# Two graph-attention layers and a graph convolution over sorted edges

A Trainium2 kernel in raw Bass, and a series of changes to it. Each change is traced through the code, then its result is given.

The kernel sorts the edges into slots grouped by node block, then alternates node stages with three passes over the edges. In `stage1` to `stage3` each step handles seven node blocks, with buffers such as `e_in`, `e_out` and `x_buf` split into two halves that alternate by step. The sync queue issues the plain loads and stores, Pool gathers rows through the five-slot `idx_ring` and adds residuals, and the tensor, scalar and vector engines do the matmuls, copies and elementwise work. Semaphores order everything: many compute counts are compared through `done` and `freed` with a credit of 8, and each stage DMA adds 16 to its count. The helper `alone` makes the queue wait for the earlier steps' DMAs on a semaphore before it issues the next step's on it.

## The inputs

The reference program's inputs, by name, type and shape:

~~~text
x: float32 [12500, 256]
src: int32 [200000]
dst: int32 [200000]
edge_weight: float32 [200000]
L0_gnn_W_P_w: float32 [256, 128]
L0_gnn_W_P_b: float32 [128]
L0_gnn_W_pos: float32 [1, 128]
L0_gnn_q1: float32 [128, 128]
L0_gnn_k1: float32 [128, 128]
L0_gnn_v1: float32 [128, 128]
L0_gnn_ln1_s: float32 [128]
L0_gnn_ln1_b: float32 [128]
L0_gnn_q2: float32 [128, 128]
L0_gnn_k2: float32 [128, 128]
L0_gnn_v2: float32 [128, 128]
L0_gnn_ln2_s: float32 [128]
L0_gnn_ln2_b: float32 [128]
L0_gnn_inv_w: float32 [128, 256]
L0_gnn_inv_b: float32 [256]
L1_gnn_w_nbr: float32 [256, 256]
L1_gnn_w_own: float32 [256, 256]
L1_gnn_bias: float32 [256]
~~~

## The kernel

This version passes the check below. Parts that the changes do not touch are left out, as marked.

~~~python
import concourse.bass as bass
from concourse import mybir
from contextlib import ExitStack
P = 128
FP32 = mybir.dt.float32
BF16 = mybir.dt.bfloat16
I32 = mybir.dt.int32
U32 = mybir.dt.uint32
I16 = mybir.dt.int16
ALU = mybir.AluOpType
ACT = mybir.ActivationFunctionType
AX = mybir.AxisListType
BLOCKS = 7
TILES = 4
GROUPS = 20
RING = 5
HOTS = 4
CREDIT = 8
COLS = 8
def cdiv(a, b):
    return -(-a // b)
def done(n):
    return n + (1 + CREDIT)
def freed(n, slots):
    return n + (1 + CREDIT - slots)
def gnn_kernel(nc, x, src, dst, edge_weight, W_P_w, W_P_b, W_pos, q1, k1, v1, ln1_s, ln1_b,
               q2, k2, v2, ln2_s, ln2_b, inv_w, inv_b, w_nbr, w_own, bias, out):
    N, F = x.shape
    E = src.shape[0]
    D = q1.shape[0]
    H = 8
    HD = D // H
    MSG = D + H
    NB = cdiv(N, P)
    LAST = N - (NB - 1) * P
    KB = NB + 1
    KC = cdiv(KB, 2) * 2
    C = cdiv(cdiv(E + P, P), 2 * COLS) * 2 * COLS
    STEPS = C // COLS // 2
    NT = cdiv(cdiv(C * P + KB * (P - 1), P), TILES * GROUPS) * TILES * GROUPS
    GRID = cdiv(NT, P)
    NODE_STEPS = NB // BLOCKS
    EDGE_STEPS = NT // (TILES * GROUPS)
    EPS = 1e-5
    CHUNK = P * 3
    assert NB % (2 * BLOCKS) == 0 and D == P and F == 2 * P and STEPS <= NB
    ctx = ExitStack()
    with ctx:
        def sb(name, shape, dt=FP32):
            return ctx.enter_context(nc.sbuf_tensor(name, shape, dt))
        def sem(name):
            return ctx.enter_context(nc.semaphore(name))
        def dram(name, shape, dt=FP32):
            return nc.dram_tensor(name, shape, dt, kind="Internal").ap()
# ... lines 55 to 97 left out
        RINGW = RING * TILES * F
        GW = TILES * P
# ... lines 100 to 112 left out
        def pair(o, width):
            return work[:, o:o + 2 * BLOCKS * width].rearrange("p (a b f) -> p a b f", a=2, f=width)
        W = 2 * BLOCKS * D
# ... lines 116 to 184 left out
        pb = [ctx.enter_context(nc.psum_tensor(f"pb{n}", [P, 512], FP32)) for n in range(4)]
        pw = [ctx.enter_context(nc.psum_tensor(f"pw{n}", [P, 2, 512], FP32)) for n in range(2)]
        hotT_ps = [pb[n][:, 0:GW // 2].bitcast(BF16) for n in range(2)]
        def pw4(n):
            return pw[n][:, :, :].rearrange("p a (b c) -> p (a b) c", b=2)
        s_const = sem("s_const")
        s_id16 = sem("s_id16")
        s_past = sem("s_past")
        s_w = sem("s_w")
        IN = 16 * (3 * ((E // C >= 16) + (E // C % 16 > 0) + (E % C > 0)) + 1 + (E % C > 0))
        s_big = [sem(f"s_big{k}") for k in range(2)]
        def names(tag, *what):
            return {w: sem(f"{tag}_{w}") for w in what}
        SCATTER = ("link", "empty_ms", "empty", "brow", "row", "base", "chain", "conv", "pos", "rec", "out0", "out1")
        src_sort = names("src_sort", "keys", "in", "edges", "cnt", "sums", "loaded", "gidx", *SCATTER)
        dst_sort = names("dst_sort", "in", "sums", *SCATTER)
        order = names("order", "edges", "link", "cnt", "sums", "brow", "row", "chunk", "rows", "node0",
                      "turned", "lanes", "slots", "loaded", "gidx")
        s_flag = sem("s_flag")
        sorts = [src_sort, order]
        node_sems = [
            names("n0", "link", "x", "bn", "sqrt", "rs", "h", "hT_ps", "hT", "mm", "emb", "eT_ps", "eT", "qkv",
                  "kv", "out_e", "out_kv"),
            names("n1", "e", "sum", "res", "bn", "sqrt", "ln", "y", "eT_ps", "eT", "qkv", "kv", "out_e", "out_kv"),
            names("n2", "x", "e", "sum", "res", "bn", "sqrt", "ln", "y", "eT_ps", "eT", "mm", "x1", "bn2", "sqrt2",
                  "rs2", "h", "out_x", "out_h"),
            names("n3", "c", "x", "e", "bias", "hT_ps", "hT", "mm", "o", "out")]
        s_idx = [sem(f"s_idx{r}") for r in range(RING)]
        s_rows = [sem(f"s_rows{r}") for r in range(RING)]
        def idx_in(which, i, g):
            return 16 * (i * (GROUPS // RING) + (g // RING + 1 + which * EDGE_STEPS * (GROUPS // RING)))
        def rows_in(which, i, g):
            return 16 * TILES * (i * (GROUPS // RING) + (g // RING + 1 + which * EDGE_STEPS * (GROUPS // RING)))
# ... lines 218 to 220 left out
        CLEARS = (1, NODE_STEPS, NODE_STEPS + 1)
        def stored(eng, which):
            s = node_sems[which]
            for k in (("out_e", "out_kv"), ("out_e", "out_kv"), ("out_x", "out_h"))[which]:
                eng.wait_ge(s[k], 16 * (NB if which == 0 else NODE_STEPS))
        block = ctx.enter_context(nc.Block())
        def tile_blocks(engine, n):
            _, values = nc.values_load_multi_w_load_instructions(
                blk_row[0:1, bass.ds(n * TILES, TILES)], engines=[engine], min_val=0, max_val=KB - 1,
                skip_runtime_bounds_check_because="the sort caps each at the last block")
            return values
        def unordered(engine):
            _, values = nc.values_load_multi_w_load_instructions(
                flag[0:1, 0:1], engines=[engine], min_val=0, max_val=1,
                skip_runtime_bounds_check_because="it is a minimum with 1")
            return values[0]
        def give_credit(eng, sems):
            for s in sems:
                eng.sem_inc(s, CREDIT)
        def steps(eng, step, lag, head):
            def at(m, par):
                step(m, lambda k: (par - k) % 2, lambda k: not isinstance(m, int) or 0 <= m - k < NODE_STEPS)
            head = min(head, NODE_STEPS)
            for m in range(head):
                at(m, m % 2)
            if NODE_STEPS > head:
                with eng.Fori(head // 2, NODE_STEPS // 2) as i:
                    for par in range(2):
                        at(i * 2 + par, par)
            for m in range(NODE_STEPS, NODE_STEPS + lag):
                at(m, m % 2)
        def bank(b, j):
            return (b * BLOCKS + j) % 2
        mm_banks = [pb[0], pb[1], pb[2], pb[3], pw[1][:, 0, :], pw[1][:, 1, :]]
        def mm_bank(j):
            return mm_banks[j % 6], {0: 1, 6: 6}.get(j, 7)
        NODE_DVE = ("x1", "o")
        NODE_ACT = ("h", "hT", "emb", "eT", "kv")
        NODE_PE = ("hT_ps", "mm", "eT_ps", "qkv")
        EDGE_DVE = ("hot", "prod", "score", "clip", "msg", "add")
        EDGE_ACT = ("hot32", "hotT", "exp")
        EDGE_PE = ("hotT_ps", "q", "agg")
        @block.sync
        def _(sp):
            def row(v):
                return v.rearrange("(a n) -> a n", a=1) if len(v.shape) == 1 else v
            for ap, s in ((wp[:, :, :], W_P_w.rearrange("(k p) n -> p k n", p=P)),
                          (wn[:, :, :], w_nbr.rearrange("(k p) n -> p k n", p=P)),
                          (wo[:, :, :], w_own.rearrange("(k p) n -> p k n", p=P)),
                          (winv[:, :], inv_w),
                          (wqkv1[:, 0:D], q1), (wqkv1[:, D:2 * D], k1), (wqkv1[:, 2 * D:3 * D], v1),
                          (wqkv2[:, 0:D], q2), (wqkv2[:, D:2 * D], k2), (wqkv2[:, 2 * D:3 * D], v2)):
                sp.dma_start(ap, s).then_inc(s_w, 16)
            for ap, s in ((pbias[:, 0, :], W_P_b), (pbias[:, 1, :], W_pos),
                          (lns[:, 0, 0, :], ln1_s), (lns[:, 0, 1, :], ln1_b),
                          (lns[:, 1, 0, :], ln2_s), (lns[:, 1, 1, :], ln2_b),
                          (invb[:, :], inv_b), (cbias[:, :], bias)):
                w = row(s)
                sp.dma_start(ap, w.to_broadcast([P, w.shape[1]])).then_inc(s_w, 16)
            def load_lists(which):
                s = sorts[which]
                slots, to = ((slots_src, slot_src), (slots_dst, slot_dst))[which]
                sp.dma_start(to[:, :, :], slots.rearrange("(p t) w -> p t w", p=P)).then_inc(s["loaded"], 16)
                sp.dma_start(blk_row[:, :], (blocks_src, blocks_dst)[which].rearrange("(a n) -> a n", a=1))\
                    .then_inc(s["row"], 16)
            def store_blocks(s, to):
                sp.wait_ge(s["brow"], 1)
                sp.dma_start(to.rearrange("(p c) -> p c", p=P), blk_i[:, :]).then_inc(s["row"], 16)
                sp.wait_ge(s["row"], 16)
            def scattered(s):
                for par in range(2):
                    sp.wait_ge(s[f"out{par}"], 16 * COLS * STEPS)
            s = src_sort
            full, rest = E // C, E % C
            fold = full // 16 * 16
            sp.wait_ge(s["keys"], 1)
            for v, to in ((src, key_int), (dst, oth_int), (edge_weight, wgt)):
                for a, b in ((0, fold), (fold, full)):
                    if b > a:
                        sp.dma_start(to[a:b, :], v[a * C:b * C].rearrange("(p c) -> p c", c=C)).then_inc(s["in"], 16)
                if rest:
                    sp.dma_start(to[full:full + 1, 0:rest],
                                 v[full * C:E].rearrange("(p c) -> p c", p=1)).then_inc(s["in"], 16)
            with nc.allow_non_contiguous_dma(reason="one element of a partition, once"):
                sp.dma_start(next_int[0:full - 1, :], dst[C:full * C].rearrange("(p c) -> p c", c=C)[:, 0:1])\
                    .then_inc(s["in"], 16)
            if rest:
                sp.dma_start(next_int[full - 1:full, :],
                             dst[full * C:full * C + 1].rearrange("(p c) -> p c", p=1)).then_inc(s["in"], 16)
            sp.wait_ge(s["empty_ms"], 1)
            sp.dma_start(slots_src.rearrange("(p t) w -> p t w", p=P), empty_src[:, :, :]).then_inc(s["empty"], 16)
            sp.wait_ge(s["edges"], 2)
            sp.dma_start(edge_rec.rearrange("a b -> (a b)").rearrange("(p c w) -> p c w", p=P, w=3), edges[:, :, :])\
                .then_inc(order["edges"], 16)
            store_blocks(s, blocks_src)
            s = node_sems[0]
            sp.wait_ge(s_const, 9)
            def store0(n):
                at = bass.ds(n * P, P)
                sp.wait_ge(s["emb"], done(n))
                sp.sem_inc(s_past, 1)
                sp.dma_start(emb1_dram[at, :], e0[:, :]).then_inc(s["out_e"], 16)
                sp.wait_ge(s["kv"], done(n))
                sp.sem_inc(s_past, 1)
                sp.dma_start(kv_table[at, :], kv0[:, :]).then_inc(s["out_kv"], 16)
            sp.dma_start(x0[:, :], x[0:P, :]).then_inc(s["x"], 16)
            with sp.Fori(1, NB - 1) as n:
                sp.wait_ge(s["h"], n + CREDIT)
                sp.sem_inc(s_past, 1)
                sp.dma_start(x0[:, :], x[bass.ds(n * P, P), :]).then_inc(s["x"], 16)
                store0(n - 1)
            sp.wait_ge(s["h"], done(NB - 2))
            sp.dma_start(x0[0:LAST, :], x[(NB - 1) * P:N, :]).then_inc(s["x"], 16)
            store0(NB - 2)
            store0(NB - 1)
            scattered(src_sort)
            load_lists(0)
            store_blocks(order, blocks_dst)
            sp.wait_ge(order["lanes"], GRID)
            sp.dma_start(slots_dst.rearrange("(p t) w -> p (t w)", p=P), by_lane_flat[:, 0:NT * 3]).then_inc(order["slots"], 16)
            sp.wait_ge(order["slots"], 16)
            sp.wait_ge(s_flag, 1)
            with sp.If(unordered(mybir.EngineType.SP)):
                s = dst_sort
                sp.dma_start(rec_dst[:, :, :], edge_rec.rearrange("a b -> (a b)").rearrange("(p c w) -> p c w", p=P, w=3))\
                    .then_inc(s["in"], 16)
                sp.wait_ge(s["empty_ms"], 1)
                sp.dma_start(slots_dst.rearrange("(p t) w -> p t w", p=P), empty_dst[:, :, :]).then_inc(s["empty"], 16)
                store_blocks(s, blocks_dst)
                scattered(s)
            def rows_of(table, m):
                return table[bass.ds(m * (BLOCKS * P), BLOCKS * P), :].rearrange("(b p) f -> p b f", p=P)
            def rows_of_x(m):
                whole = BLOCKS - 1
                lanes = slice(0, LAST if isinstance(m, int) and m == NODE_STEPS - 1 else P)
                return (whole, bass.ds(m * (BLOCKS * P), whole * P), lanes,
                        bass.ds(m * (BLOCKS * P) + whole * P, lanes.stop))
            def gather_lists(which, slots_idx):
                s = edge_sems[which]
                free = "msg" if which < 2 else "agg"
                with sp.Fori(0, EDGE_STEPS) as i:
                    for g in range(GROUPS):
                        n = i * GROUPS + g
                        sp.wait_ge(s[free], freed(n, RING))
                        sp.sem_inc(s_past, 1)
                        sp.dma_start(idx_ring[:, g % RING, :], slots_idx[:, bass.ds(n * TILES, TILES)])\
                            .then_inc(s_idx[g % RING], 16)
            sp.wait_ge(sorts[0]["gidx"], 1)
            gather_lists(0, gidx)
            sp.wait_ge(edge_sems[0]["add"], CREDIT + NT)
            def alone(sem, value, others):
                if others:
                    sp.wait_ge(sem, value)
                    sp.sem_inc(s_past, 1)
            def stage1(m, buf, on):
                s = node_sems[1]
                if on(0):
                    if on(2):
                        sp.wait_ge(s["res"], m - 1)
                        sp.sem_inc(s_past, 1)
                    alone(s["e"], m * 16, on(1))
                    sp.dma_start(e_in[:, buf(0), :, :], rows_of(emb1_dram, m)).then_inc(s["e"], 16)
                if on(2):
                    sp.wait_ge(s["y"], m - 1)
                    sp.sem_inc(s_past, 1)
                    alone(s["out_e"], (m - 2) * 16, on(3))
                    sp.dma_start(rows_of(emb2_dram, m - 2), e_out[:, buf(2), :, :]).then_inc(s["out_e"], 16)
                    sp.wait_ge(s["kv"], done((m - 2) * BLOCKS + BLOCKS - 1))
                    sp.sem_inc(s_past, 1)
                    alone(s["out_kv"], (m - 2) * 16, on(3))
                    sp.dma_start(rows_of(kv_table2, m - 2), kv_out[:, buf(2), :, :]).then_inc(s["out_kv"], 16)
            steps(sp, stage1, 2, 4)
            gather_lists(1, gidx)
            sp.wait_ge(edge_sems[1]["add"], CREDIT + NT)
            load_lists(1)
            def stage2(m, buf, on):
                s = node_sems[2]
                if on(0):
                    if on(2):
                        sp.wait_ge(s["res"], m - 1)
                        sp.sem_inc(s_past, 1)
                    alone(s["e"], m * 16, on(1))
                    sp.dma_start(e_in[:, buf(0), :, :], rows_of(emb2_dram, m)).then_inc(s["e"], 16)
                if on(2):
                    sp.wait_ge(s["x1"], done((m - 2) * BLOCKS + BLOCKS - 1))
                    sp.sem_inc(s_past, 1)
                    alone(s["out_x"], (m - 2) * 16, on(3))
                    sp.dma_start(rows_of(x1_dram, m - 2), x_buf[:, buf(2), :, :]).then_inc(s["out_x"], 16)
                if on(3):
                    sp.wait_ge(s["h"], done((m - 3) * BLOCKS + BLOCKS - 1))
                    sp.sem_inc(s_past, 1)
                    alone(s["out_h"], (m - 3) * 16, on(4))
                    sp.dma_start(rows_of(h_table, m - 3), h_out[:, buf(3), :, :]).then_inc(s["out_h"], 16)
                if on(1):
                    if on(3):
                        sp.wait_ge(s["out_x"], (m - 2) * 16)
                        sp.sem_inc(s_past, 1)
                    whole, a, lanes, b = rows_of_x(m - 1)
                    alone(s["x"], (m - 1) * 32, on(2))
                    sp.dma_start(x_buf[:, buf(1), 0:whole, :], x[a, :].rearrange("(b p) f -> p b f", p=P)).then_inc(s["x"], 16)
                    sp.dma_start(x_buf[lanes, buf(1), whole, :], x[b, :]).then_inc(s["x"], 16)
            steps(sp, stage2, 3, 4)
            sp.wait_ge(sorts[1]["gidx"], 1)
            gather_lists(2, gidx)
            sp.wait_ge(edge_sems[2]["add"], CREDIT + NT)
            def stage3(m, buf, on):
                s = node_sems[3]
                if on(0):
                    if on(2):
                        sp.wait_ge(s["hT_ps"], done((m - 2) * BLOCKS + BLOCKS - 1))
                        sp.sem_inc(s_past, 1)
                    alone(s["x"], m * 16, on(1))
                    sp.dma_start(x_buf[:, buf(0), :, :], rows_of(h_table, m)).then_inc(s["x"], 16)
                    if on(2):
                        sp.wait_ge(s["out"], (m - 1) * 32)
                        sp.sem_inc(s_past, 1)
                    alone(s["e"], m * 16, on(1))
                    sp.dma_start(h_out[:, buf(0), :, :], rows_of(x1_dram, m)).then_inc(s["e"], 16)
                if on(1):
                    sp.wait_ge(s["o"], done((m - 1) * BLOCKS + BLOCKS - 1))
                    sp.sem_inc(s_past, 1)
                    whole, a, lanes, b = rows_of_x(m - 1)
                    alone(s["out"], (m - 1) * 32, on(2))
                    sp.dma_start(out[a, :].rearrange("(b p) f -> p b f", p=P), h_out[:, buf(1), 0:whole, :]).then_inc(s["out"], 16)
                    sp.dma_start(out[b, :], h_out[lanes, buf(1), whole, :]).then_inc(s["out"], 16)
            steps(sp, stage3, 1, 2)
            sp.wait_ge(node_sems[3]["out"], NODE_STEPS * 32)
            sp.wait_ge(node_sems[1]["out_e"], NODE_STEPS * 16)
        @block.gpsimd
        def _(pool):
            pool.iota(iota_n[:, :], pattern=[[1, P]], base=0, channel_multiplier=0,
                      allow_small_or_imprecise_dtypes=True).then_inc(s_const, 1)
            pool.iota(grid[:, :], pattern=[[1, GRID]], base=0, channel_multiplier=GRID,
                      allow_small_or_imprecise_dtypes=True).then_inc(s_const, 1)
            pool.memset(ident[:, :], 0.0).then_inc(s_const, 1)
            pool.memset(ones[:, :], 1.0).then_inc(s_const, 1)
            pool.memset(zero[:, :], 0.0)
            pool.memset(below[:, :], 1.0).then_inc(s_const, 1)
            pool.wait_ge(s_const, 5)
            pool.affine_select(out=ident[:, :], in_=ident[:, :], compare_op=ALU.not_equal, fill=1.0,
                               base=0, pattern=[[-1, P]], channel_multiplier=1).then_inc(s_const, 1)
            pool.affine_select(out=below[:, :], in_=below[:, :], compare_op=ALU.is_gt, fill=0.0,
                               base=0, pattern=[[1, P]], channel_multiplier=-1).then_inc(s_const, 1)
            pool.memset(q_sb[:, NB, :], 0.0).then_inc(s_const, 1)
            pool.memset(work[:, :], 0.0).then_inc(s_const, 1)
            def scatters(s, slots, width):
                pool.wait_ge(s["empty"], 16)
                with pool.Fori(0, STEPS) as i:
                    for par in range(2):
                        n = i * 2 + par
                        pool.wait_ge(s["pos"], done(n))
                        pool.wait_ge(s["rec"], done(n))
                        pool.sem_inc(s_past, 1)
                        for u in range(COLS):
                            pool.indirect_dma_start(
                                out=slots[:, :], out_offset=bass.IndirectOffsetOnAxis(ap=pos_ring[:, par, u:u + 1], axis=0),
                                in_=rec_ring[:, par, u, 0:width], in_offset=None).then_inc(s[f"out{par}"], 16)
            scatters(src_sort, slots_src, 2)
            pool.wait_ge(order["edges"], 16)
            pool.wait_ge(order["chunk"], 1)
            for j in range(GRID):
                pool.indirect_dma_start(
                    out=by_tile[:, j, :, :].rearrange("p e w -> p (e w)"), out_offset=None, in_=edge_rec[:, :],
                    in_offset=bass.IndirectOffsetOnAxis(ap=chunk[:, j:j + 1], axis=0)).then_inc(order["rows"], 16)
            pool.wait_ge(s_flag, 1)
            with pool.If(unordered(mybir.EngineType.Pool)):
                scatters(dst_sort, slots_dst, 3)
                for par in range(2):
                    pool.wait_ge(dst_sort[f"out{par}"], 16 * COLS * STEPS)
            def gathers(which, table):
                with pool.Fori(0, EDGE_STEPS) as i:
                    for g in range(GROUPS):
                        r = g % RING
                        pool.wait_ge(s_idx[r], idx_in(which, i, g))
                        pool.sem_inc(s_past, 1)
                        for u in range(TILES):
                            pool.indirect_dma_start(
                                out=rows[:, r, u, :], out_offset=None, in_=table[:, :],
                                in_offset=bass.IndirectOffsetOnAxis(ap=idx_ring[:, r, u:u + 1], axis=0)).then_inc(s_rows[r], 16)
            pool.wait_ge(order["slots"], 16)
            pool.memset(agg_sb[:, :, :], 0.0).then_inc(edge_sems[0]["clear"], 1)
            stored(pool, 0)
            gathers(0, kv_table)
            def residuals(which):
                s = node_sems[which]
                clear = edge_sems[which]["clear"]
                def step(m, buf, on):
                    if on(0):
                        pool.wait_ge(s["e"], (m + 1) * 16)
                        pool.wait_ge(s["sum"], m * 3 + 3)
                        pool.tensor_tensor(y_buf[:, buf(0), :, :], y_buf[:, buf(0), :, :], e_in[:, buf(0), :, :],
                                           ALU.add).then_inc(s["res"], 1)
                        pool.tensor_copy(agg_sb[:, bass.ds(m * BLOCKS, BLOCKS), :],
                                         zero[:, 0:1].unsqueeze(1).to_broadcast([P, BLOCKS, MSG])).then_inc(clear, 1)
                    if on(1):
                        pool.wait_ge(s["ln"], m * 4)
                        if which == 1 and on(3):
                            pool.wait_ge(s["out_e"], (m - 2) * 16)
                            pool.wait_ge(s["eT_ps"], done((m - 3) * BLOCKS + BLOCKS - 1))
                        e_new = (e_out if which == 1 else y_buf)[:, buf(1), :, :]
                        pool.tensor_tensor(e_new, y_buf[:, buf(1), :, :],
                                           lns[:, which - 1, 1, :].unsqueeze(1).to_broadcast([P, BLOCKS, D]), ALU.add)\
                            .then_inc(s["y"], 1)
                steps(pool, step, 1, 4)
            residuals(1)
            stored(pool, 1)
# ... lines 527 to 534 left out
            def step3(m, buf, on):
                if on(2):
                    pool.wait_ge(s["hT_ps"], done((m - 2) * BLOCKS + BLOCKS - 1))
                pool.tensor_copy(c_buf[:, buf(0), :, :], conv_sb[:, bass.ds(m * BLOCKS, BLOCKS), :]).then_inc(s["c"], 1)
                pool.wait_ge(s["e"], (m + 1) * 16)
                pool.tensor_tensor(h_out[:, buf(0), :, :], h_out[:, buf(0), :, :],
                                   cbias[:, :].unsqueeze(1).to_broadcast([P, BLOCKS, F]), ALU.add).then_inc(s["bias"], 1)
            steps(pool, step3, 0, 2)
        @block.scalar
        def _(act):
# ... lines 545 to 556 left out
            def stage0(n):
# ... lines 558 to 565 left out
                if not first:
                    act.wait_ge(s["out_e"], n * 16)
                act.wait_ge(s["mm"], done(n))
                act.copy(e0[:, :], pb[3][:, 0:D]).then_inc(s["emb"], 1)
# ... lines 570 to 574 left out
                if not first:
                    act.wait_ge(s["out_kv"], n * 16)
                act.copy(kv0[:, :], pw[1][:, 0, D:3 * D]).then_inc(s["kv"], 1)
            def root0(n):
                act.wait_ge(node_sems[0]["bn"], n * 3 + 3)
                act.activation(sd[:, 0, 0:1], sd[:, 0, 0:1], ACT.Sqrt).then_inc(node_sems[0]["sqrt"], 1)
            def records(s, recs, width, blocks):
                act.wait_ge(s["base"], 1)
                def step(i):
                    for par in range(2):
                        n = i * 2 + par
                        if not isinstance(i, int):
                            act.wait_ge(s[f"out{par}"], i * (16 * COLS))
                        act.copy(rec_ring[:, par, :, 0:width], recs[:, bass.ds(n * COLS, COLS), :]).then_inc(s["rec"], 1)
                        if blocks:
                            (root0 if par == 0 else stage0)(i)
# ... lines 591 to 630 left out
            def act1(m, buf, on):
# ... lines 632 to 635 left out
                if on(1):
                    if on(3):
                        act.wait_ge(s["out_kv"], (m - 2) * 16)
                    for t in range(BLOCKS + 1):
                        j = t
# ... lines 641 to 647 left out
                        if 0 <= j:
# ... lines 649 to 652 left out
                            act.copy(kv_out[:, buf(1), j, :], pw[1][:, b, D:3 * D]).then_inc(s["kv"], 1)
            steps(act, act1, 1, 4)
            attention_act(1)
            act.wait_ge(sorts[1]["loaded"], 16)
            act.wait_ge(edge_sems[1]["add"], CREDIT + NT)
            act.copy(gidx[:, :], slot_dst[:, :, 1]).then_inc(sorts[1]["gidx"], 1)
            def act2(m, buf, on):
                s = node_sems[2]
                if on(3):
                    act.wait_ge(s["rs2"], m * 2 - 4)
                    if on(5):
                        act.wait_ge(s["out_h"], (m - 4) * 16)
                    for j in range(BLOCKS):
                        act.activation(h_out[:, buf(3), j, :], x_buf[:, buf(3), j, :], ACT.Relu, bias=nb[:, 1, j:j + 1],
# ... lines 667 to 677 left out
                if on(2):
                    act.wait_ge(s["bn2"], m * 3 - 3)
                    act.activation(sd[:, 1, :], sd[:, 1, :], ACT.Sqrt).then_inc(s["sqrt2"], 1)
            steps(act, act2, 3, 6)
            def act3(m, buf, on):
                s = node_sems[3]
                for j in range(BLOCKS):
                    n = m * BLOCKS + j
                    b = bank(buf(0), j)
                    act.wait_ge(s["hT_ps"], done(n))
                    act.wait_ge(s["mm"], freed(n, 2))
                    act.copy(hsT[:, b, :], pb[b][:, :]).then_inc(s["hT"], 1)
            steps(act, act3, 0, 0)
        @block.tensor
        def _(pe):
# ... lines 693 to 771 left out
            def pe1(m, buf, on):
                s = node_sems[1]
                if on(1):
                    pe.wait_ge(s["y"], m)
                    for t in range(BLOCKS + 1):
# ... lines 777 to 783 left out
                        if 0 <= j:
# ... lines 785 to 788 left out
                            nc.tensor.matmul(pw[1][:, b, 0:3 * D], eT[:, b, :], wqkv2[:, :], start=True, stop=True)\
                                .then_inc(s["qkv"], 1)
            steps(pe, pe1, 1, 2)
            attention_pe(1)
            def pe2(m, buf, on):
                s = node_sems[2]
                if on(1):
                    pe.wait_ge(s["y"], m)
                    for t in range(BLOCKS + 1):
# ... lines 798 to 804 left out
                        if 0 <= j:
# ... lines 806 to 810 left out
                            nc.tensor.matmul(to[:, 0:F], eT[:, bank(buf(1), j), :], winv[:, :], start=False, stop=True)\
                                .then_inc(s["mm"], 1)
            steps(pe, pe2, 1, 2)
            s = edge_sems[2]
            pe.wait_ge(s["clear"], CLEARS[2])
# ... lines 816 to 826 left out
            def pe3(m, buf, on):
# ... lines 828 to 830 left out
                for t in range(BLOCKS + 1):
# ... lines 832 to 844 left out
                    if j >= 0:
# ... lines 846 to 853 left out
                        last.then_inc(s["mm"], 1)
            steps(pe, pe3, 0, 0)
        @block.vector
        def _(dve):
            V = nc.vector
# ... lines 859 to 863 left out
            def chain_of(s):
                count = [0]
                def link(ins):
                    count[0] += 1
                    ins.then_inc(s["link"], 1)
                    dve.wait_ge(s["link"], count[0])
                return link
            def shifted(link, to, value):
                link(V.tensor_copy(tot_i[:, :], value))
                link(V.tensor_scalar(tot_i[:, :], tot_i[:, :], 7, None, ALU.arith_shift_right))
                link(V.tensor_copy(to[:, :], tot_i[:, :]))
            def tile_table(link, s):
                for j in range(GRID):
                    link(V.tensor_scalar(junk[:, :], tend[:, :], grid[:, j:j + 1], 0.0, ALU.is_le, ALU.add,
                                         accum_out=blk_f[:, j:j + 1]))
                link(V.tensor_scalar(blk_f[:, :], blk_f[:, :], float(NB), None, ALU.min))
                link(V.tensor_copy(blk_i[:, :], blk_f[:, :]))
                dve.sem_inc(s["brow"], 1)
            def slot_table(link, s):
                link(V.tensor_scalar(tot[:, :], pb[2][:, 0:KB], float(P - 1), None, ALU.add))
                shifted(link, ntile, tot[:, :])
                link(V.tensor_tensor_scan(tend[:, :], ones[:, 0:KB], ntile[:, :], 0.0, ALU.mult, ALU.add))
                link(V.tensor_tensor(nxt[:, :], tend[:, :], ntile[:, :], ALU.subtract))
                link(V.scalar_tensor_tensor(nxt[:, :], nxt[:, :], float(P), pb[1][:, 0:KB], ALU.mult, ALU.add))
                tile_table(link, s)
                dve.sem_inc(s["base"], 1)
            def count_dst(n):
                dve.wait_ge(order["cnt"], freed(n, 1))
                V.tensor_scalar(junk16[:, 0, :], dst16[:, :], iota_n[:, bass.ds(n, 1)], 0.0, ALU.is_equal, ALU.add,
                                accum_out=cnt_dst[:, bass.ds(n, 1)]).then_inc(order["cnt"], 1)
            def means(s, n, part, base, source, blocks, eps):
                b = slice(0, blocks)
                for j in range(blocks):
                    last = V.bn_stats(st6[:, n, j, :], source[:, j, :])
                last.then_inc(s[part], 1)
                dve.wait_ge(s[part], base + 1)
                dve.sem_inc(s_past, 1)
                for j in range(blocks):
                    last = V.bn_aggr(mv[:, n, j, :], st6[:, n, j, :])
                last.then_inc(s[part], 1)
                dve.wait_ge(s[part], base + 2)
                V.tensor_scalar(sd[:, n, b], mv[:, n, b, 1], eps, None, ALU.add).then_inc(s[part], 1)
            def scales(s, n, part, base, blocks):
                b = slice(0, blocks)
                V.reciprocal(rs[:, n, b], sd[:, n, b]).then_inc(s[part], 1)
                dve.wait_ge(s[part], base + 1)
                V.scalar_tensor_tensor(nb[:, n, b], mv[:, n, b, 0], -1.0, rs[:, n, b], ALU.mult, ALU.mult)\
                    .then_inc(s[part], 1)
            def means0(n):
                s = node_sems[0]
                dve.wait_ge(s["x"], n * 16 + 16)
                means(s, 0, "bn", n * 3, x0.unsqueeze(1), 1, EPS)
            def scales0(n):
                s = node_sems[0]
                dve.wait_ge(s["sqrt"], n + 1)
                dve.wait_ge(s["h"], freed(n, 1))
                scales(s, 0, "rs", n * 2, 1)
            def positions(s, with_blocks):
                dve.sem_inc(s["chain"], 1)
                def step(i):
                    if with_blocks:
# ... lines 925 to 961 left out
            link(V.memset(next_int[:, :], NB * P))
            dve.sem_inc(s["keys"], 1)
            link(V.memset(empty_src[:, :, 0], -1.0))
            link(V.memset(empty_src[:, :, 1], 0.0))
            dve.sem_inc(s["empty_ms"], 1)
            dve.wait_ge(s["in"], IN)
            link(V.tensor_scalar(blk_int[:, :], key_int[:, :], 7, None, ALU.arith_shift_right))
# ... lines 969 to 980 left out
            link(V.tensor_tensor(viol[:, 1:2], edges[:, C - 1, 0:1], next_f[:, :], ALU.is_gt))
            dve.sem_inc(s["cnt"], 1)
            link(V.tensor_copy(key_blk[:, :], blk_int[:, :]))
            link(V.tensor_copy(rec_src[:, :, 0], key_int[:, :]))
            link(V.scalar_tensor_tensor(rec_src[:, :, 0], key_blk[:, :], -float(P), rec_src[:, :, 0], ALU.mult, ALU.add))
            link(V.tensor_scalar(rec_src[:, :, 1], oth_int[:, :], 0, N - 1, ALU.max, ALU.min))
            link(V.tensor_scalar(edges[:, :, 1], key_int[:, :], 0, N - 1, ALU.max, ALU.min))
            dve.sem_inc(s["edges"], 1)
            link(V.tensor_scalar(blk_int[:, :], oth_int[:, :], 7, None, ALU.arith_shift_right))
            link(V.tensor_copy(dst16[:, :], blk_int[:, :]))
# ... lines 991 to 993 left out
            link(V.tensor_scalar(flag[:, :], flag_f[:, :], 1.0, None, ALU.min))
            dve.sem_inc(s_flag, 1)
            slot_table(link, s)
            positions(s, True)
# ... lines 998 to 1023 left out
            link(V.tensor_scalar(chunk[:, :], chunk_f[:, :], float(C - 1), None, ALU.min))
            dve.sem_inc(s["chunk"], 1)
            tile_table(link, s)
            link(V.tensor_scalar(node0[:, :], blk_f[:, :], -float(P), None, ALU.mult))
# ... lines 1028 to 1031 left out
            with dve.If(unordered(mybir.EngineType.DVE)):
# ... lines 1033 to 1041 left out
                link(V.memset(empty_dst[:, :, 1:3], 0.0))
                dve.sem_inc(s["empty_ms"], 1)
                dve.wait_ge(s["sums"], 1)
                slot_table(link, s)
                positions(s, False)
            def add_tile(s, n, u, buf, blk, to, width):
                if u == 0:
                    dve.wait_ge(s["agg"], done(n))
                dve.wait_ge(s["add"], n * TILES + (u + CREDIT))
                last = V.tensor_tensor(to[:, bass.ds(blk, 1), :], to[:, bass.ds(blk, 1), :],
                                       pw4(buf)[:, u:u + 1, 0:width], ALU.add)
                last.then_inc(s["add"], 1)
# ... lines 1054 to 1098 left out
            def weighted_means(s, m, b):
                at = bass.ds(m * BLOCKS, BLOCKS)
                V.tensor_scalar(rnorm[:, :, :], agg_sb[:, at, D:MSG], 1e-8, None, ALU.add).then_inc(s["sum"], 1)
                dve.wait_ge(s["sum"], m * 3 + 1)
                V.reciprocal(rnorm[:, :, :], rnorm[:, :, :]).then_inc(s["sum"], 1)
                dve.wait_ge(s["sum"], m * 3 + 2)
                V.tensor_tensor(y_buf[:, b, :, :].rearrange("p b (h d) -> p b h d", d=HD),
                                agg_sb[:, at, 0:D].rearrange("p b (h d) -> p b h d", d=HD),
                                rnorm[:, :, :].unsqueeze(3).to_broadcast([P, BLOCKS, H, HD]), ALU.mult)\
                    .then_inc(s["sum"], 1)
            def normalised(s, layer, m, b):
                dve.wait_ge(s["sqrt"], m + 1)
                scales(s, 0, "ln", m * 4, BLOCKS)
                dve.wait_ge(s["ln"], m * 4 + 2)
                for j in range(BLOCKS):
                    last = V.tensor_scalar(y_buf[:, b, j, :], y_buf[:, b, j, :], rs[:, 0, j:j + 1], nb[:, 0, j:j + 1],
                                           ALU.mult, ALU.add)
                last.then_inc(s["ln"], 1)
                dve.wait_ge(s["ln"], m * 4 + 3)
                V.tensor_tensor(y_buf[:, b, :, :], y_buf[:, b, :, :],
                                lns[:, layer, 0, :].unsqueeze(1).to_broadcast([P, BLOCKS, D]), ALU.mult)\
                    .then_inc(s["ln"], 1)
            def dve1(m, buf, on):
                s = node_sems[1]
                if on(0):
                    if on(2):
                        dve.wait_ge(s["y"], m - 1)
                    weighted_means(s, m, buf(0))
                if on(1):
                    normalised(s, 0, m - 1, buf(1))
                if on(0):
                    dve.wait_ge(s["res"], m + 1)
                    means(s, 0, "bn", m * 3, y_buf[:, buf(0), :, :], BLOCKS, 1e-6)
# ... lines 1132 to 1156 left out
            def dve3(m, buf, on):
                s = node_sems[3]
                dve.wait_ge(s["bias"], m + 1)
                for j in range(BLOCKS):
                    n = m * BLOCKS + j
                    dve.wait_ge(s["mm"], done(n))
                    V.tensor_tensor(h_out[:, buf(0), j, :], pb[2 + bank(buf(0), j)][:, 0:F], h_out[:, buf(0), j, :],
                                    ALU.add).then_inc(s["o"], 1)
            dve.wait_ge(src_sort["row"], 32)
            attention(0)
            steps(dve, dve1, 1, 2)
            attention(1)
            steps(dve, dve2, 3, 4)
            s = edge_sems[2]
            dve.wait_ge(sorts[1]["row"], 32)
            stored(dve, 2)
            dve.wait_ge(s["clear"], CLEARS[2])
            with dve.Fori(0, EDGE_STEPS) as i:
                for t in range(GROUPS + 2):
# ... lines 1176 to 1179 left out
                    for u in range(TILES):
                        if c >= 0:
                            add_tile(s, nc_, u, c % 2, blks[u], conv_sb, F)
                        if a < GROUPS:
# ... lines 1184 to 1186 left out
                            if u == TILES - 1:
                                last.then_inc(s["hot"], 1)
            steps(dve, dve3, 0, 0)
_INS = ['x', 'src', 'dst', 'edge_weight', 'L0_gnn_W_P_w', 'L0_gnn_W_P_b', 'L0_gnn_W_pos', 'L0_gnn_q1', 'L0_gnn_k1',
        'L0_gnn_v1', 'L0_gnn_ln1_s', 'L0_gnn_ln1_b', 'L0_gnn_q2', 'L0_gnn_k2', 'L0_gnn_v2', 'L0_gnn_ln2_s',
        'L0_gnn_ln2_b', 'L0_gnn_inv_w', 'L0_gnn_inv_b', 'L1_gnn_w_nbr', 'L1_gnn_w_own', 'L1_gnn_bias']
def kernel(**inputs):
# ... lines 1194 to 1199 left out
    for name in _INS:
        a = _np.ascontiguousarray(inputs[name])
        arrays[f"in_{name}_dram"] = a
        args.append(nc.dram_tensor(f"in_{name}_dram", a.shape, _mybir.dt.from_np(a.dtype), kind="ExternalInput").ap())
    shape = tuple(inputs["x"].shape)
    args.append(nc.dram_tensor("out_0_dram", shape, _mybir.dt.float32, kind="ExternalOutput").ap())
# ... lines 1206 to 1209 left out
~~~

## The check

Each version is built for the chip and then run in the instruction-level simulator with its race detector on. The run must end, and the outputs must be finite and agree with the reference within bounds. A version can fail by a data race (a PSUM bank conflict among them), a semaphore race, a deadlock, NaN or inf, wrong values, a read of memory that it has not written, or a refusal by the build. The simulator fills memory that was never written with NaN and refuses most reads of bytes that still belong to an earlier tile.

## Change 1, to the kernel above

~~~diff
--- before.py
+++ after.py
@@ -318,15 +318,12 @@
             def store0(n):
                 at = bass.ds(n * P, P)
                 sp.wait_ge(s["emb"], done(n))
-                sp.sem_inc(s_past, 1)
                 sp.dma_start(emb1_dram[at, :], e0[:, :]).then_inc(s["out_e"], 16)
                 sp.wait_ge(s["kv"], done(n))
-                sp.sem_inc(s_past, 1)
                 sp.dma_start(kv_table[at, :], kv0[:, :]).then_inc(s["out_kv"], 16)
             sp.dma_start(x0[:, :], x[0:P, :]).then_inc(s["x"], 16)
             with sp.Fori(1, NB - 1) as n:
                 sp.wait_ge(s["h"], n + CREDIT)
-                sp.sem_inc(s_past, 1)
                 sp.dma_start(x0[:, :], x[bass.ds(n * P, P), :]).then_inc(s["x"], 16)
                 store0(n - 1)
             sp.wait_ge(s["h"], done(NB - 2))
@@ -362,34 +359,24 @@
                     for g in range(GROUPS):
                         n = i * GROUPS + g
                         sp.wait_ge(s[free], freed(n, RING))
-                        sp.sem_inc(s_past, 1)
                         sp.dma_start(idx_ring[:, g % RING, :], slots_idx[:, bass.ds(n * TILES, TILES)])\
                             .then_inc(s_idx[g % RING], 16)
             sp.wait_ge(sorts[0]["gidx"], 1)
             gather_lists(0, gidx)
             sp.wait_ge(edge_sems[0]["add"], CREDIT + NT)
-            def alone(sem, value, others):
-                if others:
-                    sp.wait_ge(sem, value)
-                    sp.sem_inc(s_past, 1)
             def stage1(m, buf, on):
                 s = node_sems[1]
                 if on(0):
                     if on(2):
                         sp.wait_ge(s["res"], m - 1)
                         sp.sem_inc(s_past, 1)
-                    alone(s["e"], m * 16, on(1))
                     sp.dma_start(e_in[:, buf(0), :, :], rows_of(emb1_dram, m)).then_inc(s["e"], 16)
                 if on(2):
                     sp.wait_ge(s["y"], m - 1)
-                    sp.sem_inc(s_past, 1)
-                    alone(s["out_e"], (m - 2) * 16, on(3))
                     sp.dma_start(rows_of(emb2_dram, m - 2), e_out[:, buf(2), :, :]).then_inc(s["out_e"], 16)
                     sp.wait_ge(s["kv"], done((m - 2) * BLOCKS + BLOCKS - 1))
-                    sp.sem_inc(s_past, 1)
-                    alone(s["out_kv"], (m - 2) * 16, on(3))
                     sp.dma_start(rows_of(kv_table2, m - 2), kv_out[:, buf(2), :, :]).then_inc(s["out_kv"], 16)
-            steps(sp, stage1, 2, 4)
+            steps(sp, stage1, 2, 2)
             gather_lists(1, gidx)
             sp.wait_ge(edge_sems[1]["add"], CREDIT + NT)
             load_lists(1)
@@ -399,24 +386,18 @@
                     if on(2):
                         sp.wait_ge(s["res"], m - 1)
                         sp.sem_inc(s_past, 1)
-                    alone(s["e"], m * 16, on(1))
                     sp.dma_start(e_in[:, buf(0), :, :], rows_of(emb2_dram, m)).then_inc(s["e"], 16)
                 if on(2):
                     sp.wait_ge(s["x1"], done((m - 2) * BLOCKS + BLOCKS - 1))
-                    sp.sem_inc(s_past, 1)
-                    alone(s["out_x"], (m - 2) * 16, on(3))
                     sp.dma_start(rows_of(x1_dram, m - 2), x_buf[:, buf(2), :, :]).then_inc(s["out_x"], 16)
                 if on(3):
                     sp.wait_ge(s["h"], done((m - 3) * BLOCKS + BLOCKS - 1))
-                    sp.sem_inc(s_past, 1)
-                    alone(s["out_h"], (m - 3) * 16, on(4))
                     sp.dma_start(rows_of(h_table, m - 3), h_out[:, buf(3), :, :]).then_inc(s["out_h"], 16)
                 if on(1):
                     if on(3):
                         sp.wait_ge(s["out_x"], (m - 2) * 16)
                         sp.sem_inc(s_past, 1)
                     whole, a, lanes, b = rows_of_x(m - 1)
-                    alone(s["x"], (m - 1) * 32, on(2))
                     sp.dma_start(x_buf[:, buf(1), 0:whole, :], x[a, :].rearrange("(b p) f -> p b f", p=P)).then_inc(s["x"], 16)
                     sp.dma_start(x_buf[lanes, buf(1), whole, :], x[b, :]).then_inc(s["x"], 16)
             steps(sp, stage2, 3, 4)
@@ -429,18 +410,14 @@
                     if on(2):
                         sp.wait_ge(s["hT_ps"], done((m - 2) * BLOCKS + BLOCKS - 1))
                         sp.sem_inc(s_past, 1)
-                    alone(s["x"], m * 16, on(1))
                     sp.dma_start(x_buf[:, buf(0), :, :], rows_of(h_table, m)).then_inc(s["x"], 16)
                     if on(2):
                         sp.wait_ge(s["out"], (m - 1) * 32)
                         sp.sem_inc(s_past, 1)
-                    alone(s["e"], m * 16, on(1))
                     sp.dma_start(h_out[:, buf(0), :, :], rows_of(x1_dram, m)).then_inc(s["e"], 16)
                 if on(1):
                     sp.wait_ge(s["o"], done((m - 1) * BLOCKS + BLOCKS - 1))
-                    sp.sem_inc(s_past, 1)
                     whole, a, lanes, b = rows_of_x(m - 1)
-                    alone(s["out"], (m - 1) * 32, on(2))
                     sp.dma_start(out[a, :].rearrange("(b p) f -> p b f", p=P), h_out[:, buf(1), 0:whole, :]).then_inc(s["out"], 16)
                     sp.dma_start(out[b, :], h_out[lanes, buf(1), whole, :]).then_inc(s["out"], 16)
             steps(sp, stage3, 1, 2)
~~~

The change drops the `alone` helper with all its calls, removes the `s_past` increments after many waits on the sync queue, and starts the `stage1` loop at head 2. Two things are to be checked: whether each wait on `s["e"]` passes only once the load it names has landed in `e_in`, and whether the `out_x` wait in `stage2` guarantees that the store reading that `x_buf` half has finished.

`stage1` loads half m % 2 of `e_in` at step m and adds 16 to `s["e"]`. At m = 0 and m = 1 `on(2)` is false, so nothing on the queue separates the two loads. Pool's `residuals` waits for `(m + 1) * 16`, which is 16 at m = 0, then reads half 0. The Trainium skill's page "DMA: Bandwidth & Descriptors" states that up to 16 engines post +1 each, and that a later DMA's early engines can fill an earlier one's count. Ten increments from load 0 and six from load 1 make 16 while six engines still owe rows to half 0.

In `stage2` the `out_x` wait names stores 0 to m - 3. Store m - 3 is queued in step m - 1 ahead of that step's `x` loads, and store m - 2 waits for `x1`, which counts rows finished in the half those loads filled. An increment lands after its engine's earlier writes, and both transfers use 16 engines, so this place holds. `stage2` and `stage3` repeat the paired loads, but `stage1` runs first and lets Pool add rows that have not landed.

Verdict: it fails with a semaphore race.

Result: the version failed with a semaphore race.

~~~text
SemaphoreRace: Pool (I-1634) waits for semaphore $170 n1_e >= 16, which can be met by SP (I-377) (incremented it to 16) and also by SP (I-378) (incremented it to 32): on hardware the wait may pass after either.
~~~

## Change 2, to the kernel above

This one passes the check and is taken as given; some later changes start from it.

~~~diff
--- before.py
+++ after.py
@@ -318,15 +318,12 @@
             def store0(n):
                 at = bass.ds(n * P, P)
                 sp.wait_ge(s["emb"], done(n))
-                sp.sem_inc(s_past, 1)
                 sp.dma_start(emb1_dram[at, :], e0[:, :]).then_inc(s["out_e"], 16)
                 sp.wait_ge(s["kv"], done(n))
-                sp.sem_inc(s_past, 1)
                 sp.dma_start(kv_table[at, :], kv0[:, :]).then_inc(s["out_kv"], 16)
             sp.dma_start(x0[:, :], x[0:P, :]).then_inc(s["x"], 16)
             with sp.Fori(1, NB - 1) as n:
                 sp.wait_ge(s["h"], n + CREDIT)
-                sp.sem_inc(s_past, 1)
                 sp.dma_start(x0[:, :], x[bass.ds(n * P, P), :]).then_inc(s["x"], 16)
                 store0(n - 1)
             sp.wait_ge(s["h"], done(NB - 2))
@@ -362,7 +359,6 @@
                     for g in range(GROUPS):
                         n = i * GROUPS + g
                         sp.wait_ge(s[free], freed(n, RING))
-                        sp.sem_inc(s_past, 1)
                         sp.dma_start(idx_ring[:, g % RING, :], slots_idx[:, bass.ds(n * TILES, TILES)])\
                             .then_inc(s_idx[g % RING], 16)
             sp.wait_ge(sorts[0]["gidx"], 1)
@@ -382,11 +378,9 @@
                     sp.dma_start(e_in[:, buf(0), :, :], rows_of(emb1_dram, m)).then_inc(s["e"], 16)
                 if on(2):
                     sp.wait_ge(s["y"], m - 1)
-                    sp.sem_inc(s_past, 1)
                     alone(s["out_e"], (m - 2) * 16, on(3))
                     sp.dma_start(rows_of(emb2_dram, m - 2), e_out[:, buf(2), :, :]).then_inc(s["out_e"], 16)
                     sp.wait_ge(s["kv"], done((m - 2) * BLOCKS + BLOCKS - 1))
-                    sp.sem_inc(s_past, 1)
                     alone(s["out_kv"], (m - 2) * 16, on(3))
                     sp.dma_start(rows_of(kv_table2, m - 2), kv_out[:, buf(2), :, :]).then_inc(s["out_kv"], 16)
             steps(sp, stage1, 2, 4)
@@ -408,7 +402,6 @@
                     sp.dma_start(rows_of(x1_dram, m - 2), x_buf[:, buf(2), :, :]).then_inc(s["out_x"], 16)
                 if on(3):
                     sp.wait_ge(s["h"], done((m - 3) * BLOCKS + BLOCKS - 1))
-                    sp.sem_inc(s_past, 1)
                     alone(s["out_h"], (m - 3) * 16, on(4))
                     sp.dma_start(rows_of(h_table, m - 3), h_out[:, buf(3), :, :]).then_inc(s["out_h"], 16)
                 if on(1):
@@ -438,7 +431,6 @@
                     sp.dma_start(h_out[:, buf(0), :, :], rows_of(x1_dram, m)).then_inc(s["e"], 16)
                 if on(1):
                     sp.wait_ge(s["o"], done((m - 1) * BLOCKS + BLOCKS - 1))
-                    sp.sem_inc(s_past, 1)
                     whole, a, lanes, b = rows_of_x(m - 1)
                     alone(s["out"], (m - 1) * 32, on(2))
                     sp.dma_start(out[a, :].rearrange("(b p) f -> p b f", p=P), h_out[:, buf(1), 0:whole, :]).then_inc(s["out"], 16)
~~~

## Change 3, on top of change 2

~~~diff
--- before.py
+++ after.py
@@ -359,6 +359,7 @@
                     for g in range(GROUPS):
                         n = i * GROUPS + g
                         sp.wait_ge(s[free], freed(n, RING))
+                        sp.sem_inc(s_past, 1)
                         sp.dma_start(idx_ring[:, g % RING, :], slots_idx[:, bass.ds(n * TILES, TILES)])\
                             .then_inc(s_idx[g % RING], 16)
             sp.wait_ge(sorts[0]["gidx"], 1)
@@ -374,16 +375,13 @@
                     if on(2):
                         sp.wait_ge(s["res"], m - 1)
                         sp.sem_inc(s_past, 1)
-                    alone(s["e"], m * 16, on(1))
                     sp.dma_start(e_in[:, buf(0), :, :], rows_of(emb1_dram, m)).then_inc(s["e"], 16)
                 if on(2):
                     sp.wait_ge(s["y"], m - 1)
-                    alone(s["out_e"], (m - 2) * 16, on(3))
                     sp.dma_start(rows_of(emb2_dram, m - 2), e_out[:, buf(2), :, :]).then_inc(s["out_e"], 16)
                     sp.wait_ge(s["kv"], done((m - 2) * BLOCKS + BLOCKS - 1))
-                    alone(s["out_kv"], (m - 2) * 16, on(3))
                     sp.dma_start(rows_of(kv_table2, m - 2), kv_out[:, buf(2), :, :]).then_inc(s["out_kv"], 16)
-            steps(sp, stage1, 2, 4)
+            steps(sp, stage1, 2, 2)
             gather_lists(1, gidx)
             sp.wait_ge(edge_sems[1]["add"], CREDIT + NT)
             load_lists(1)
@@ -393,23 +391,18 @@
                     if on(2):
                         sp.wait_ge(s["res"], m - 1)
                         sp.sem_inc(s_past, 1)
-                    alone(s["e"], m * 16, on(1))
                     sp.dma_start(e_in[:, buf(0), :, :], rows_of(emb2_dram, m)).then_inc(s["e"], 16)
                 if on(2):
                     sp.wait_ge(s["x1"], done((m - 2) * BLOCKS + BLOCKS - 1))
-                    sp.sem_inc(s_past, 1)
-                    alone(s["out_x"], (m - 2) * 16, on(3))
                     sp.dma_start(rows_of(x1_dram, m - 2), x_buf[:, buf(2), :, :]).then_inc(s["out_x"], 16)
                 if on(3):
                     sp.wait_ge(s["h"], done((m - 3) * BLOCKS + BLOCKS - 1))
-                    alone(s["out_h"], (m - 3) * 16, on(4))
                     sp.dma_start(rows_of(h_table, m - 3), h_out[:, buf(3), :, :]).then_inc(s["out_h"], 16)
                 if on(1):
                     if on(3):
                         sp.wait_ge(s["out_x"], (m - 2) * 16)
                         sp.sem_inc(s_past, 1)
                     whole, a, lanes, b = rows_of_x(m - 1)
-                    alone(s["x"], (m - 1) * 32, on(2))
                     sp.dma_start(x_buf[:, buf(1), 0:whole, :], x[a, :].rearrange("(b p) f -> p b f", p=P)).then_inc(s["x"], 16)
                     sp.dma_start(x_buf[lanes, buf(1), whole, :], x[b, :]).then_inc(s["x"], 16)
             steps(sp, stage2, 3, 4)
@@ -422,17 +415,14 @@
                     if on(2):
                         sp.wait_ge(s["hT_ps"], done((m - 2) * BLOCKS + BLOCKS - 1))
                         sp.sem_inc(s_past, 1)
-                    alone(s["x"], m * 16, on(1))
                     sp.dma_start(x_buf[:, buf(0), :, :], rows_of(h_table, m)).then_inc(s["x"], 16)
                     if on(2):
                         sp.wait_ge(s["out"], (m - 1) * 32)
                         sp.sem_inc(s_past, 1)
-                    alone(s["e"], m * 16, on(1))
                     sp.dma_start(h_out[:, buf(0), :, :], rows_of(x1_dram, m)).then_inc(s["e"], 16)
                 if on(1):
                     sp.wait_ge(s["o"], done((m - 1) * BLOCKS + BLOCKS - 1))
                     whole, a, lanes, b = rows_of_x(m - 1)
-                    alone(s["out"], (m - 1) * 32, on(2))
                     sp.dma_start(out[a, :].rearrange("(b p) f -> p b f", p=P), h_out[:, buf(1), 0:whole, :]).then_inc(s["out"], 16)
                     sp.dma_start(out[b, :], h_out[lanes, buf(1), whole, :]).then_inc(s["out"], 16)
             steps(sp, stage3, 1, 2)
~~~

The change restores the `s_past` increment in `gather_lists`, removes every call of `alone` and the increment after the `x1` wait, and gives `stage1` a head of 2. Two things are to be checked: whether the `out_x` wait in `stage2` covers the store that reads the `x_buf` half being reloaded, and whether each `s["e"]` wait in `residuals` proves that its own `e_in` load has landed.

At `stage2` step m the `x` loads refill the half that store m - 3 reads, after `sp.wait_ge(s["out_x"], (m - 2) * 16)`. Stores 0 to m - 2 are queued by then, so the count could mix two stores only if store m - 3 were open when store m - 2 was issued. Store m - 3 was queued in step m - 1 ahead of that step's `x` loads. All 16 engines serve both, and an engine's increment lands after its earlier writes. Store m - 2 waits for `x1`, which counts rows finished in the half those loads filled, so store m - 3 is complete first and this place holds.

In `stage1` the loads for m = 0 and m = 1 follow each other with no wait, since `on(2)` is false, and together they raise `s["e"]` to 32. `residuals` waits for 16 at m = 0 before it adds half 0 of `e_in`. Eight engines that have finished both loads supply 16 while the other eight have posted nothing. Pool can then add rows that have not arrived. `stage2` and `stage3` repeat this pair later.

Verdict: it fails with a semaphore race.

Result: the version failed with a semaphore race.

~~~text
SemaphoreRace: Pool (I-1694) waits for semaphore $170 n1_e >= 16, which can be met by SP (I-397) (incremented it to 16) and also by SP (I-398) (incremented it to 32): on hardware the wait may pass after either.
~~~

## Change 4, on top of change 2

~~~diff
--- before.py
+++ after.py
@@ -393,12 +393,9 @@
                     if on(2):
                         sp.wait_ge(s["res"], m - 1)
                         sp.sem_inc(s_past, 1)
-                    alone(s["e"], m * 16, on(1))
                     sp.dma_start(e_in[:, buf(0), :, :], rows_of(emb2_dram, m)).then_inc(s["e"], 16)
                 if on(2):
                     sp.wait_ge(s["x1"], done((m - 2) * BLOCKS + BLOCKS - 1))
-                    sp.sem_inc(s_past, 1)
-                    alone(s["out_x"], (m - 2) * 16, on(3))
                     sp.dma_start(rows_of(x1_dram, m - 2), x_buf[:, buf(2), :, :]).then_inc(s["out_x"], 16)
                 if on(3):
                     sp.wait_ge(s["h"], done((m - 3) * BLOCKS + BLOCKS - 1))
~~~

In `stage2` the change removes the `alone` calls on `e` and `out_x` and the `s_past` increment after the `x1` wait. Two things are to be checked: whether an `s["e"]` count reached by two `e_in` loads still identifies the load that its waiter needs, and whether the later `out_x` wait proves that the store from the `x_buf` half about to be reloaded is complete.

`stage2` step 0 queues the load of half 0 of `e_in` and nothing else, because `on(1)`, `on(2)` and `on(3)` are false. Step 1 starts with the load of half 1, and with `on(2)` still false no wait stands before it. Each load covers 128 partitions, so 16 engines post one increment each to `s["e"]`. `residuals(2)` waits for `(m + 1) * 16`, which is 16 at m = 0. Thirteen engines done with load 0, three of them also done with load 1, give 16 while three engines still owe rows to half 0. Pool's addition can read those rows early, so the count no longer identifies its load.

The `out_x` wait concerns store m - 3. From m = 4 the kept `alone(s["out_h"], (m - 3) * 16, on(4))` waits for a store queued in step m - 1 directly after store m - 3. At m = 3 the `x1` wait stands behind the `x` loads that step 2 queued after store 0. Increments land after the engine's earlier writes, so this place holds, and the `e` count decides.

Verdict: it fails with a semaphore race.

Result: the version failed with a semaphore race.

~~~text
SemaphoreRace: Pool (I-2154) waits for semaphore $184 n2_e >= 16, which can be met by SP (I-726) (incremented it to 16) and also by SP (I-727) (incremented it to 32): on hardware the wait may pass after either.
~~~

## Change 5, to the kernel above

~~~diff
--- before.py
+++ after.py
@@ -403,8 +403,6 @@
                     sp.dma_start(e_in[:, buf(0), :, :], rows_of(emb2_dram, m)).then_inc(s["e"], 16)
                 if on(2):
                     sp.wait_ge(s["x1"], done((m - 2) * BLOCKS + BLOCKS - 1))
-                    sp.sem_inc(s_past, 1)
-                    alone(s["out_x"], (m - 2) * 16, on(3))
                     sp.dma_start(rows_of(x1_dram, m - 2), x_buf[:, buf(2), :, :]).then_inc(s["out_x"], 16)
                 if on(3):
                     sp.wait_ge(s["h"], done((m - 3) * BLOCKS + BLOCKS - 1))
~~~

In `stage2` the change removes the `s_past` increment and the `alone` call on `out_x` that stand between the `x1` wait and the store to `x1_dram`. Two things are to be checked: whether the `x1` wait alone orders that store behind the writes to `x_buf`, and whether the `out_x` wait before the next `x` load can be met only by the stores it is meant to count.

`done((m - 2) * BLOCKS + BLOCKS - 1)` is 15 at m = 2: the credit of 8 and seven blocks. In general it counts every block of groups 0 to m - 2 as finished, and the store reads group m - 2. The deleted `alone` waited for earlier stores, which only read `x_buf` and fill other rows of `x1_dram`; the deleted increment only raised `s_past`. Neither ordered the writes to `x_buf` that this store must follow, so for them the `x1` wait suffices.

The `out_x` wait asks for stores 0 to m - 3 while store m - 2 is already queued. Store m - 3 was queued in step m - 1 ahead of that step's `x` loads, which filled the half where `x1` counts group m - 2. By the Trainium skill's page "DMA: Bandwidth & Descriptors" an increment lands only after its engine's earlier writes, and with 128 partitions store and load both use 16 engines. So `out_x` stands at `(m - 2) * 16` before store m - 2 is issued, and none of that store's increments is needed. The half is free for reloading.

Verdict: it passes the check.

Result: the version passed the check.
